# A change to a kernel

A Trainium2 kernel in raw Bass. Each change is traced through the code before it is run; then its result is given, and at the end why.

## The inputs

From the reference program:

~~~python
kernel_name = 'mk_dlrm_tower_d1_rec_r8_78c79f'
~~~

The reference program's inputs, by name, type and shape:

~~~text
dense_ctx: float32 [2048, 16]
ids: int32 [2048, 32]
tbl_0: float32 [1250, 64]
tbl_1: float32 [1250, 64]
tbl_2: float32 [125000, 64]
tbl_3: float32 [1250, 64]
tbl_4: float32 [1250, 64]
tbl_5: float32 [1250, 64]
tbl_6: float32 [1000, 64]
tbl_7: float32 [12500, 64]
tbl_8: float32 [1000, 64]
tbl_9: float32 [1000, 64]
tbl_10: float32 [1250, 64]
tbl_11: float32 [125000, 64]
tbl_12: float32 [125000, 64]
tbl_13: float32 [12500, 64]
tbl_14: float32 [12500, 64]
tbl_15: float32 [12500, 64]
tbl_16: float32 [12500, 64]
tbl_17: float32 [1000, 64]
tbl_18: float32 [1000, 64]
tbl_19: float32 [1250, 64]
tbl_20: float32 [1000, 64]
tbl_21: float32 [1250, 64]
tbl_22: float32 [1250, 64]
tbl_23: float32 [12500, 64]
tbl_24: float32 [1000, 64]
tbl_25: float32 [12500, 64]
tbl_26: float32 [1000, 64]
tbl_27: float32 [12500, 64]
tbl_28: float32 [1000, 64]
tbl_29: float32 [1000, 64]
tbl_30: float32 [1000, 64]
tbl_31: float32 [1000, 64]
W_top1: float32 [512, 512]
b_top1: float32 [512]
W_top2: float32 [512, 256]
b_top2: float32 [256]
W_top3: float32 [256, 1]
~~~

## The kernel

This version passes the check below. Parts that the changes do not touch are left out, as marked.

~~~python
from contextlib import ExitStack
import numpy as np
import concourse.bass as bass
from concourse import mybir
F32 = mybir.dt.float32
BF16 = mybir.dt.bfloat16
I32 = mybir.dt.int32
U32 = mybir.dt.uint32
ALU = mybir.AluOpType
ACT = mybir.ActivationFunctionType
AX = mybir.AxisListType
P = 128
BATCH = 2048
D = 64
TILES = BATCH // P
GROUPS = 4
GT = TILES // GROUPS
GB = GT * P
# ... lines 19 to 36 stand in the diff
PACKS_B = -(-(NSMALL - 2 * PACKS_A) // 2)
PACKS = PACKS_A + PACKS_B
NA, NB = 2 * PACKS_A, NSMALL - 2 * PACKS_A
SROWS = PACKS_A * QA + PACKS_B * QB
CA_COLS = NA * QA
SCOLS = CA_COLS + NB * QB
SCOLS_PAD = 2 * SROWS
# ... lines 44 to 51 stand in the diff
ONE = 3 * NSTREAM
assert FROWS <= FPAD
FEAT_BATCHES = [(0, GT), (GT, TILES - GT)]
FEAT_BANKS = [(0, 0, GT), (1, 0, GT), (0, GT, 6), (0, GT + 6, 6), (1, GT, 6), (1, GT + 6, 6)]
FEAT_NEEDS = [1, 2, 3, 3, 4, 4]
FEAT_BESIDE = {9: (2, 3), 12: (4, 5)}
DENSE = 16
H1, H2 = 512, 256
K1 = FIELDS * (FIELDS - 1) // 2 + DENSE
# ... lines 61 to 88 stand in the diff
    ctx = ExitStack()
    with ctx:
        def sb(name, shape, dt):
            return ctx.enter_context(nc.sbuf_tensor(name, shape, dt))
        def ps(name, shape, dt=F32):
# ... lines 94 to 117 stand in the diff
        rest = sb("rest", [P, SROWS], F32)
        parts = sb("parts", [P, 3, SCOLS_PAD], BF16)
        msums = sb("msums", [P, QM], F32)
# ... lines 121 to 136 stand in the diff
        prods = sb("prods", [P, TILES * QM], F32)
        prod = prods[:, 0:GT * SCOLS].rearrange("p (t c) -> p t c", t=GT)
        prodm = prods[:, :].rearrange("p (t q) -> p t q", t=TILES)
        s = sb("s", [P, TILES, FIELDS], F32)
        dense_sb = sb("dense_sb", [P, TILES, DENSE], F32)
        zT = sb("zT", [P, 2, KE, GB], F32)
        w1_sb = sb("w1_sb", [P, K1 // P, H1], F32)
        w2_sb = sb("w2_sb", [P, H1 // P, H2], F32)
        w3_sb = sb("w3_sb", [P, H2 // P], F32)
        b1_sb = sb("b1_sb", [P, MT1], F32)
        b2_sb = sb("b2_sb", [P, MT2], F32)
        y_sb = sb("y_sb", [P, TILES], F32)
        psD = ps("psD", [P, 3, 512])
        psL = ps("psL", [P, 2, 512])
        psZ = ps("psZ", [P, 1, 512])
        psH = ps("psH", [P, 2, 512])
        psY = psL[:, 0, 0:TILES]
        d_ids = sem("d_ids")
        d_q = sem("d_q")
# ... lines 156 to 167 stand in the diff
        chain = sem("chain")
        feat_ready = sem("feat_ready")
        featT_done = sem("featT_done")
        featT_copied = sem("featT_copied")
        dist_done = sem("dist_done")
        hot_done = sem("hot_done")
        small_summed = sem("small_summed")
        mid_summed = sem("mid_summed")
        parts_ready = sem("parts_ready")
# ... lines 177 to 183 stand in the diff
        zT_done = sem("zT_done")
        zT_copied = sem("zT_copied")
        h_done = sem("h_done")
        part_copied = sem("part_copied")
        h1_added = sem("h1_added")
        h1_ready = sem("h1_ready")
        h2_ready = sem("h2_ready")
        y_done = sem("y_done")
        y_copied = sem("y_copied")
        def z_bank(u, c):
            return psZ[:, 0, :] if u < GROUPS or c == 0 else psD[:, 0, :]
        block = ctx.enter_context(nc.Block())
        @block.sync
# ... lines 197 to 222 stand in the diff
            sp.wait_ge(d_out, 16)
        @block.gpsimd
        def _(pool):
            pool.memset(ident[:, :], 0.0).then_inc(ident_zero, 1)
            pool.memset(identb[:, :], 0.0).then_inc(ident_zero, 1)
            pool.wait_ge(ident_zero, 2)
            for m in (identb, ident):
# ... lines 230 to 255 stand in the diff
                act.activation((featAT, featBT)[which][:, t0 * P:(t0 + nt) * P],
                               psH[0:FPAD, i % 2, :].bitcast(BF16)[:, 0:nt * P], ACT.Copy).then_inc(featT_copied, 1)
            def indicator(dst, cols, tiles=None):
                nonlocal n
                act.wait_ge(dist_done, n + 1)
# ... lines 261 to 263 left out
                act.activation(dst, src, ACT.Relu, bias=1.0, scale=-1.0).then_inc(hot_done, 1)
                n += 1
            def small_hot(g, i):
# ... lines 267 to 280 stand in the diff
                    indicator(maskm[:, k % 2, (i - GROUPS) * GT:(i - GROUPS + 1) * GT, :], GT * QM, GT)
            def copy_zT(u, c):
                if u >= 2:
                    act.wait_ge(h_done, l1_done(u - 2))
                act.wait_ge(zT_done, u * KE + c + 1)
                act.activation(zT[:, u % 2, c, :], z_bank(u, c), ACT.Copy).then_inc(zT_copied, 1)
            def early_part(u):
                for m in range(MT1):
                    for k, i in mid_hots_beside(u, m):
                        mid_hot(k, i)
                    act.wait_ge(h_done, MT1 * u + m + 1)
                    act.activation(h1part[:, u, m, :], psH[:, (MT1 * u + m) % 2, :], ACT.Identity,
                                   bias=b1_sb[:, m:m + 1]).then_inc(part_copied, 1)
                    if u + 1 < GROUPS and m >= MT1 - KE:
                        copy_zT(u + 1, m - (MT1 - KE))
# ... lines 296 to 302 stand in the diff
                    small_hot(g, i)
            act.wait_ge(d_vec, 48)
            for c in range(KE):
# ... lines 306 to 311 stand in the diff
                for m in range(MT1):
                    act.wait_ge(h1_added, MT1 * g + m + 1)
                    act.activation(h1T[:, g % 2, m, :], h1T[:, g % 2, m, :], ACT.Relu).then_inc(h1_ready, 1)
                if g >= 1:
                    act.wait_ge(y_done, g)
                for m in range(MT2):
                    n_h = l1_done(GROUPS + g) + m
                    act.wait_ge(h_done, n_h + 1)
                    act.activation(h2T[:, m, :], psH[:, n_h % 2, :], ACT.Relu,
                                   bias=b2_sb[:, m:m + 1]).then_inc(h2_ready, 1)
                    if m == 0 and g + 1 < GROUPS:
                        for c in range(KE):
# ... lines 324 to 327 left out
        def _(dve):
            v = nc.vector
            done = [0]
            def link(ins):
                done[0] += 1
                ins.then_inc(chain, 1)
                dve.wait_ge(chain, done[0])
            for ft in (featA, featB):
                v.memset(ft[:, :, ONE:FPAD], 1.0)
            link(v.memset(parts[:, :, :], 0.0))
            dve.wait_ge(d_ids, 16)
            dve.wait_ge(d_q, 16)
            def features(ft, t0, nt):
                x, x1, x2 = (ft[:, t0:t0 + nt, i * NSTREAM:(i + 1) * NSTREAM] for i in range(3))
# ... lines 342 to 344 left out
                v.tensor_tensor(x2, sq, x1, ALU.subtract).then_inc(feat_ready, 1)
            for b, (t0, nt) in enumerate(FEAT_BATCHES):
                tt = slice(t0, t0 + nt)
# ... lines 348 to 350 left out
                link(v.scalar_tensor_tensor(out=tmp[0][:, tt, :], in0=raw, scalar=0.5, in1=rq_b, op0=ALU.add,
                                            op1=ALU.mult))
                link(v.tensor_scalar(tmp[1][:, tt, :], tmp[0][:, tt, :], -0.5, MAGIC, ALU.add, ALU.add))
                link(v.tensor_scalar_add(hi, tmp[1][:, tt, :], -MAGIC))
                features(featA, t0, nt)
                link(v.tensor_tensor(tmp[0][:, tt, :], hi, q_b, ALU.mult))
                link(v.tensor_tensor(featB[:, tt, 0:NSTREAM], raw, tmp[0][:, tt, :], ALU.subtract))
                features(featB, t0, nt)
            def halves(i, half):
                pp = slice(half * HALF, (half + 1) * HALF)
                na = 2 * QA * PACKS_A
                return (parts[pp, i, 0:na].rearrange("p (k h q) -> p k h q", h=2, q=QA)[:, :, half, :],
                        parts[pp, i, na:SCOLS_PAD].rearrange("p (k h q) -> p k h q", h=2, q=QB)[:, :, half, :])
            def small_rows(x, half):
                pp = slice(half * HALF, (half + 1) * HALF)
                na = QA * PACKS_A
                return (x[pp, 0:na].rearrange("p (k q) -> p k q", q=QA),
                        x[pp, na:SROWS].rearrange("p (k q) -> p k q", q=QB))
            def split_small():
                for i, src in ((0, sums), (1, rest)):
                    for half in (0, 1):
                        for ab in (0, 1):
                            last = v.tensor_copy(halves(i, half)[ab], small_rows(src, half)[ab])
                    link(last)
                    for half in (0, 1):
                        dst = small_rows(rest, half) if i == 0 else halves(2, half)
                        for ab in (0, 1):
                            last = v.tensor_tensor(dst[ab], small_rows(src, half)[ab], halves(i, half)[ab],
                                                   ALU.subtract)
                    if i == 0:
                        link(last)
# ... lines 382 to 463 stand in the diff
                n = l1_done(GROUPS + g) - MT1 + m
                dve.wait_ge(h_done, n + 1)
                if g == 0 and m == 0:
# ... lines 467 to 472 stand in the diff
                v.reduce_sum(sums[:, rr], small_sb[:, rr, :], axis=AX.X).then_inc(small_summed, 1)
            dve.wait_ge(small_summed, CHUNKS)
# ... lines 475 to 506 stand in the diff
        def _(pe):
            t_ = nc.tensor
            pe.wait_ge(ident_ready, 2)
            def feat_bank(i):
                which, t0, nt = FEAT_BANKS[i]
# ... lines 512 to 514 left out
                o = psH[0:FPAD, i % 2, :].bitcast(BF16)
                for t in range(nt):
                    last = t_.transpose(o[:, t * P:(t + 1) * P], (featA, featB)[which][:, t0 + t, :], identb[:, :])
                last.then_inc(featT_done, 1)
            nd = 0
            def dist_bank():
                nonlocal nd
                if nd >= 3:
                    pe.wait_ge(hot_done, nd - 2)
                nd += 1
                return psD[:, (nd - 1) % 3, :]
# ... lines 526 to 552 stand in the diff
                    c0, c1 = pack_span(k)
                    for i in range(3):
# ... lines 555 to 583 stand in the diff
                    last = t_.transpose(z_bank(u, c)[:, t * P:(t + 1) * P], z[:, t, c * P:(c + 1) * P], ident[:, :])
                last.then_inc(zT_done, 1)
            def h_bank_free(n):
# ... lines 587 to 589 left out
                if r < MT1 * GROUPS:
                    pe.wait_ge(part_copied, r + 1)
                    return
                g, i = divmod(r - MT1 * GROUPS, MT1 + MT2)
                if i < MT1:
                    pe.wait_ge(h1_added, g * MT1 + i + 1)
                else:
                    pe.wait_ge(h2_ready, g * MT2 + i - MT1 + 1)
            def layer1(u, m):
                n = l1_done(u) - MT1 + m
                h_bank_free(n)
                k0 = 0 if u < GROUPS else KE
                for c in range(KE):
                    pe.wait_ge(zT_copied, u * KE + c + 1)
                    last = t_.matmul(psH[:, n % 2, :], w1_sb[:, k0 + c, m * P:(m + 1) * P], zT[:, u % 2, c, :],
                                     start=(c == 0), stop=(c == KE - 1))
                last.then_inc(h_done, 1)
            def layer2(g, m):
                n = l1_done(GROUPS + g) + m
                h_bank_free(n)
                for c in range(MT1):
                    pe.wait_ge(h1_ready, MT1 * g + c + 1)
                    last = t_.matmul(psH[:, n % 2, :], w2_sb[:, c, m * P:(m + 1) * P], h1T[:, g % 2, c, :],
                                     start=(c == 0), stop=(c == MT1 - 1))
# ... lines 614 to 627 stand in the diff
            pe.wait_ge(featT_copied, 2)
            for i in range(NI):
                if i in FEAT_BESIDE:
                    for bank in FEAT_BESIDE[i]:
# ... lines 632 to 652 stand in the diff
            for g in range(GROUPS):
                for m in range(MT1):
                    for k, i in mid_hots_beside(g, m):
                        mid_dist(k, i)
                    layer1(g, m)
                    if g == 0 and m == 1:
                        for t in range(2, GT):
                            small_pick(2, t)
                    if g == 0 and m == 2:
                        for t in range(GT):
# ... lines 663 to 675 stand in the diff
                    layer1(GROUPS + g, m)
                    if m == 0 and g >= 1:
                        layer3(g - 1)
                layer2(g, 0)
                if g + 1 < GROUPS:
                    for c in range(KE):
                        transposes(GROUPS + g + 1, c)
                layer2(g, 1)
            layer3(GROUPS - 1)
def lookup_constants(bf16):
    q = np.array(Q, np.float32)
# ... lines 687 to 693 stand in the diff
                c[ONE, col] = 4.0
                continue
# ... lines 696 to 698 left out
            high = float(np.float32(k * k).astype(bf16))
# ... lines 700 to 703 left out
    for pack in range(PACKS):
        for half in (0, 1):
            f = 2 * pack + half
            f_hot += [f if f < NSMALL else None] * HALF
            k_hot += list(range(HALF))
    for m in range(NMID):
        f_hot += [NSMALL + m] * P
        k_hot += list(range(P))
    f_mask = [f for f in range(NSTREAM) for _ in range(Q[f])]
    k_mask = [k for f in range(NSTREAM) for k in range(Q[f])]
    return qconst, columns(f_hot, k_hot), columns(f_mask, k_mask)
def kernel(**inputs):
# ... lines 716 to 719 left out
    def arr(name):
        return np.asarray(inputs[name])
    def padded(f, parts, q):
        t = arr(f"tbl_{f}")
        full = np.zeros((parts * q, D), t.dtype)
        full[:t.shape[0]] = t
        return full.reshape(parts, q * D)
    qconst, hotc, maskc = lookup_constants(ml_dtypes.bfloat16)
    small = []
    for pack in range(PACKS):
        q = QA if pack < PACKS_A else QB
        pair = [padded(SMALL[f], HALF, q) if f < NSMALL else np.zeros((HALF, q * D), np.float32)
# ... lines 732 to 752 stand in the diff
    arrays["w2"] = arr("W_top2").reshape(MT1, P, H2).transpose(1, 0, 2)
    arrays["b2"] = arr("b_top2").reshape(MT2, P).T
    arrays["w3"] = arr("W_top3").reshape(MT2, P).T
    arrays = {k: np.ascontiguousarray(a) for k, a in arrays.items()}
    nc = _bacc.Bacc("TRN2", target_bir_lowering=False, num_devices=1)
    ap = {k: nc.dram_tensor(f"in_{k}", a.shape, _mybir.dt.from_np(a.dtype), kind="ExternalInput").ap()
# ... lines 759 to 765 stand in the diff
~~~

## The check

Each version is built for the chip and then run in the instruction-level simulator with its race detector on. The run must end, and the outputs must be finite and agree with the reference within bounds. A version can fail by a data race, a semaphore race, a deadlock, NaN or inf, wrong values, a read of memory that it has not written, or a refusal by the build. The simulator fills memory that was never written with NaN and refuses most reads of bytes that still belong to an earlier tile. The race detector takes semaphore waits and drains, with what follows from them, as order. Queue order serves between TensorE's matmuls and transposes, except in the row-tile case below; on another engine it does not order a compute instruction's write after an earlier compute instruction's read, whatever the distance. It also counts as data races, when nothing orders them, two engines on one PSUM bank and 32-partition quadrant, reads included; two matmuls from different row tiles of one tiling mode into one bank and quadrant; and two Pool instructions in which different Q7 cores both read or both write the same 16 partitions, the cores being counted from each operand's start partition. A wait on an engine's compute instruction covers its earlier compute instructions. Most reads of SBUF or PSUM bytes last written under another tensor's name are refused, padding included.

## Change 1, to the kernel above

~~~diff
--- before.py
+++ after.py
@@ -19,18 +19,15 @@
 ROWS = [1250, 1250, 125000, 1250, 1250, 1250, 1000, 12500, 1000, 1000, 1250, 125000, 125000, 12500, 12500,
         12500, 12500, 1000, 1000, 1250, 1000, 1250, 1250, 12500, 1000, 12500, 1000, 12500, 1000, 1000, 1000, 1000]
 FIELDS = len(ROWS)
-NMID = 3
 SMALL = sorted((f for f in range(FIELDS) if ROWS[f] < 2000), key=lambda f: -ROWS[f])
 MIDDLE = [f for f in range(FIELDS) if 2000 <= ROWS[f] < 20000]
 LARGE = [f for f in range(FIELDS) if ROWS[f] >= 20000]
-GATHERED = LARGE + MIDDLE[NMID:]
-NSMALL = len(SMALL)
+NSMALL, NBIG, NMID = len(SMALL), len(LARGE), len(MIDDLE)
 NSTREAM = NSMALL + NMID
-NFIRST = 2
-NLAST = len(GATHERED) - NFIRST
-ORDER = SMALL + GATHERED[:NFIRST] + MIDDLE[:NMID - 1] + GATHERED[NFIRST:] + [MIDDLE[NMID - 1]]
-MID0 = NSMALL + NFIRST
-LAST0 = MID0 + NMID - 1
+ORDER = SMALL + LARGE + MIDDLE
+BIG0 = NSMALL
+MID0 = NSMALL + NBIG
+assert (NSMALL, NBIG, NMID) == (21, 3, 8)
 HALF = P // 2
 QA, QB = 20, 16
 PACKS_A = -(-sum(ROWS[f] > HALF * QB for f in SMALL) // 2)
@@ -44,8 +41,11 @@
 CHUNKS = 4
 CROWS = SROWS // CHUNKS
 QM = -(-12500 // P)
-SLOT = QM * D
-assert SROWS == 2 * QM and SROWS % CHUNKS == 0 and QA * HALF >= 1250 and QB * HALF >= 1000
+DH = D // 2
+SLOT = QM * DH
+NSLOT = 4
+assert SROWS == 2 * QM and CROWS * D == SLOT and SLOT // 2 <= 2048
+assert QA * HALF >= 1250 and QB * HALF >= 1000
 Q = [QA] * NA + [QB] * NB + [QM] * NMID
 FROWS = 3 * NSTREAM + 2
 FPAD = 96
@@ -61,28 +61,45 @@
 EARLY = K1 // 2
 KE = EARLY // P
 MT1, MT2 = H1 // P, H2 // P
-EARLY_J = next(j for j in range(FIELDS) if DENSE + (j + 1) * j // 2 >= EARLY)
-assert EARLY_J == NSMALL + 1 and K1 == 512 and KE == 2 and NMID == 3
 MAGIC = 1.5 * 2.0 ** 23
-def pair_col(j):
-    return DENSE + j * (j - 1) // 2
+def early_columns():
+    c = [(i, 10 + j) for i in range(10) for j in range(10)]
+    for a in (0, 10):
+        c += [(a + i, a + 5 + j) for i in range(5) for j in range(5)]
+    for d in range(1, 5):
+        c += [(5 * b + i, 5 * b + i + d) for b in range(4) for i in range(5 - d)]
+    c += [(i, 20) for i in range(20)]
+    c += [(i, 21) for i in range(21)]
+    return c + [(i, 22) for i in range(9)]
+def late_columns():
+    c = [(i, 22) for i in range(9, 22)] + [(i, 23) for i in range(23)]
+    c += [(i, MID0 + m) for m in range(NMID - 1) for i in range(MID0)]
+    c += [(24 + i, 27 + j) for i in range(3) for j in range(3)]
+    for d in (1, 2):
+        c += [(24 + 3 * b + i, 24 + 3 * b + i + d) for b in range(2) for i in range(3 - d)]
+    c += [(i, 30) for i in range(24, 30)]
+    return c + [(i, 31) for i in range(31)]
+C_RECT, C_SQ, C_DIAG, C_20, C_21, C_22 = 16, 116, 166, 206, 226, 247
+L_23, L_MID, L_RECT, L_DIAG, L_30, L_31 = 13, 36, 204, 213, 219, 225
+assert len(early_columns()) + DENSE == EARLY and len(late_columns()) == K1 - EARLY
+assert len(set(early_columns() + late_columns())) == K1 - DENSE
 def pack_span(k):
     if k < PACKS_A:
         return 2 * QA * k, 2 * QA * (k + 1)
     a = CA_COLS + 2 * QB * (k - PACKS_A)
     return a, min(a + 2 * QB, SCOLS)
-HOT_ORDER = [("small", g) for g in range(GROUPS)] + [("mid", k) for k in range(NMID)]
-PICK_ORDER = [("small", g) for g in range(GROUPS)] + [("mid", k) for k in range(NMID)]
-def hot_before(item):
-    return sum((PACKS + GT) if kind == "small" else 2 * GROUPS for kind, _ in HOT_ORDER[:HOT_ORDER.index(item)])
-def hot_after(item):
-    return hot_before(item) + ((PACKS + GT) if item[0] == "small" else 2 * GROUPS)
-def picks_after(item):
-    return GROUPS * (PICK_ORDER.index(item) + 1)
+NI = PACKS + GT
+SMALL_HOTS = GROUPS * NI
+SMALL_PICKS = TILES
+AHEAD = 40
+def mid_hots(k):
+    return SMALL_HOTS + 2 * GROUPS * k
+def mid_picks(k):
+    return SMALL_PICKS + GROUPS * k
 def mid_hots_beside(g, m):
-    k = (0, 1, NMID, 2)[g]
-    return [(k, i) for i in (2 * m, 2 * m + 1)] if k < NMID else []
-MID_PICKS = {(2, 1): 0, (2, 2): 1, (3, 3): 2}
+    return [(g, 2 * m), (g, 2 * m + 1)]
+MID_PICKS = {(1, 3): 0, (2, 3): 1, (3, 3): 2}
+PICKED_EARLY = len(MID_PICKS)
 def l1_done(u):
     return MT1 * (u + 1) if u < GROUPS else MT1 * GROUPS + (MT1 + MT2) * (u - GROUPS) + MT1
 def dlrm_tower(nc, dense, ids, qconst, hotc, maskc, small, mids, big, w1, b1, w2, b2, w3, out):
@@ -94,24 +111,25 @@
             return ctx.enter_context(nc.psum_tensor(name, shape, dt))
         def sem(name):
             return ctx.enter_context(nc.semaphore(name))
-        slots = sb("slots", [P, 2, SLOT], F32)
-        lot = sb("lot", [P, 2 * SLOT], F32)
+        slots = sb("slots", [P, NSLOT, SLOT], F32)
+        lot = sb("lot", [P, CHUNKS * SLOT], F32)
         small_sb = lot[:, :].rearrange("p (r d) -> p r d", d=D)
         h1part = lot[:, 0:MT1 * BATCH].rearrange("p (u m b) -> p u m b", u=GROUPS, m=MT1)
         h1T = lot[:, MT1 * BATCH:MT1 * BATCH + 2 * MT1 * GB].rearrange("p (u m b) -> p u m b", u=2, m=MT1)
         n_ft = TILES * FPAD // 2
-        featA, featB = (slots[:, 1, i * n_ft:(i + 1) * n_ft].bitcast(BF16).rearrange(
+        featA, featB = (slots[:, NSLOT - 1, i * n_ft:(i + 1) * n_ft].bitcast(BF16).rearrange(
             "p (t f) -> p t f", t=TILES) for i in (0, 1))
         n_id = TILES * NSTREAM
-        tmp = [slots[:, 0, i * n_id:(i + 1) * n_id].rearrange("p (t f) -> p t f", t=TILES) for i in range(3)]
-        h2T = slots[:, 1, 0:MT2 * GB].rearrange("p (m b) -> p m b", m=MT2)
-        zL = slots[:, 1, MT2 * GB:MT2 * GB + GT * EARLY].rearrange("p (t k) -> p t k", t=GT)
+        tmp = [slots[:, NSLOT - 1, 2 * n_ft + i * n_id:2 * n_ft + (i + 1) * n_id].rearrange(
+            "p (t f) -> p t f", t=TILES) for i in range(3)]
+        assert 2 * n_ft + 3 * n_id <= SLOT
+        h2T = slots[:, 0, 0:MT2 * GB].rearrange("p (m b) -> p m b", m=MT2)
         ids_sb = sb("ids_sb", [P, TILES, FIELDS], I32)
         q_sb = sb("q_sb", [P, 2, NSTREAM], F32)
         featAT = sb("featAT", [FPAD, BATCH], BF16)
         featBT = sb("featBT", [FPAD, BATCH], BF16)
-        hotc_sb = sb("hotc_sb", [FROWS, (PACKS + NMID) * P], BF16)
-        maskc_sb = sb("maskc_sb", [FROWS, SCOLS + NMID * QM], BF16)
+        hotc_sb = sb("hotc_sb", [FPAD, (PACKS + NMID) * P], BF16)
+        maskc_sb = sb("maskc_sb", [FPAD, SCOLS + NMID * QM], BF16)
         ident = sb("ident", [P, P], F32)
         identb = sb("identb", [P, P], BF16)
         sums = sb("sums", [P, SROWS], F32)
@@ -121,16 +139,13 @@
         mparts = sb("mparts", [P, 2, 3, QM], BF16)
         n_hot = PACKS * GB // 2
         area = sb("area", [P, 2 * n_hot], F32)
-        hot_at = (0, n_hot, 2 * SLOT - 2 * n_hot, 2 * SLOT - n_hot)
+        hot_at = (0, n_hot, CHUNKS * SLOT - 2 * n_hot, CHUNKS * SLOT - n_hot)
         assert hot_at[2] >= (GROUPS - 1) * MT1 * GB
         hots = [(area, area, lot, lot)[g][:, hot_at[g]:hot_at[g] + n_hot].bitcast(BF16).rearrange(
             "p (k b) -> p k b", k=PACKS) for g in range(GROUPS)]
         zE = area[:, 0:TILES * EARLY].rearrange("p (t k) -> p t k", t=TILES)
-        n_row = GT * NLAST * D
-        rows_even = sb("rows_even", [P, GT * NLAST, D], F32)
-        rows_odd = area[:, TILES * EARLY:TILES * EARLY + n_row].rearrange("p (r d) -> p r d", d=D)
-        rows = [rows_even, rows_odd]
-        rows_first = sb("rows_first", [P, TILES * NFIRST, D], F32)
+        zL = area[:, TILES * EARLY:TILES * EARLY + GT * EARLY].rearrange("p (t k) -> p t k", t=GT)
+        rows = sb("rows", [P, NBIG, TILES, D], F32)
         hotm = sb("hotm", [P, 2, BATCH], BF16)
         masks = sb("masks", [P, 2, GT, SCOLS], BF16)
         maskm = sb("maskm", [P, 2, TILES, QM], BF16)
@@ -156,12 +171,12 @@
         d_const = sem("d_const")
         d_dense = sem("d_dense")
         d_small = [sem(f"d_small{c}") for c in range(CHUNKS)]
-        d_mid = [sem(f"d_mid{k}") for k in range(NMID)]
+        d_half = [sem(f"d_half{i}") for i in range(NSLOT)]
+        d_sum = [sem(f"d_sum{i}") for i in range(NSLOT)]
         d_w1 = sem("d_w1")
         d_w2 = sem("d_w2")
         d_vec = sem("d_vec")
-        d_first = [sem(f"d_first{h}") for h in (0, 1)]
-        d_rows = [sem(f"d_rows{g}") for g in range(GROUPS)]
+        d_big = [[sem(f"d_big{f}_{g}") for g in range(GROUPS)] for f in range(NBIG)]
         d_out = sem("d_out")
         ident_zero = sem("ident_zero")
         ident_ready = sem("ident_ready")
@@ -177,7 +192,6 @@
         mparts_ready = sem("mparts_ready")
         picked = sem("picked")
         taken = sem("taken")
-        rows_summed = sem("rows_summed")
         zE_ready = sem("zE_ready")
         zL_body = sem("zL_body")
         zL_ready = sem("zL_ready")
@@ -197,26 +211,22 @@
         def _(sp):
             sp.dma_start(ids_sb[:, :, :], ids).then_inc(d_ids, 16)
             sp.dma_start(q_sb[:, :, :], qconst).then_inc(d_q, 16)
-            sp.dma_start(hotc_sb[:, :], hotc).then_inc(d_const, 16)
-            sp.dma_start(maskc_sb[:, :], maskc).then_inc(d_const, 16)
             for c in range(CHUNKS):
-                n = CROWS * D
-                sp.dma_start(lot[:, c * n:(c + 1) * n], small[:, c * n:(c + 1) * n]).then_inc(d_small[c], 16)
-            sp.wait_ge(featT_done, len(FEAT_BANKS))
+                sp.dma_start(lot[:, c * SLOT:(c + 1) * SLOT],
+                             small[:, c * SLOT:(c + 1) * SLOT]).then_inc(d_small[c], 16)
             for k in range(NMID):
-                if k == 1:
-                    sp.wait_ge(d_first[0], 16 * TILES // 2 * NFIRST)
-                    sp.wait_ge(d_first[1], 16 * TILES // 2 * NFIRST)
-                if k >= 2:
-                    sp.wait_ge(mid_summed, k - 1)
-                sp.dma_start(slots[:, k % 2, :], mids[k]).then_inc(d_mid[k], 16)
+                if k == NSLOT - 1:
+                    sp.wait_ge(featT_done, len(FEAT_BANKS))
+                if k >= NSLOT:
+                    sp.wait_ge(mid_summed, k - NSLOT + 1)
+                sp.dma_start(slots[:, k % NSLOT, :], mids[k][:, 0, :]).then_inc(d_half[k % NSLOT], 16)
                 if k == 0:
                     sp.dma_start(dense_sb[:, :, :], dense).then_inc(d_dense, 16)
                     sp.dma_start(b1_sb[:, :], b1).then_inc(d_vec, 16)
                     sp.dma_start(b2_sb[:, :], b2).then_inc(d_vec, 16)
                     sp.dma_start(w3_sb[:, :], w3).then_inc(d_vec, 16)
                     sp.dma_start(w1_sb[:, :, :], w1).then_inc(d_w1, 16)
-                if k == 2:
+                if k == NSLOT:
                     sp.dma_start(w2_sb[:, :, :], w2).then_inc(d_w2, 16)
             sp.wait_ge(y_copied, 1)
             sp.dma_start(out, y_sb[:, :]).then_inc(d_out, 16)
@@ -230,26 +240,45 @@
                 pool.affine_select(out=m[:, :], in_=m[:, :], compare_op=ALU.not_equal, fill=1.0, base=0,
                                    pattern=[[-1, P]], channel_multiplier=1).then_inc(ident_ready, 1)
             pool.wait_ge(d_ids, 16)
-            def gather(dst, f, t, landed):
+            def gather(f, t):
                 pool.indirect_dma_start(
-                    out=dst, out_offset=None, in_=big[f],
+                    out=rows[:, f, t, :], out_offset=None, in_=big[f],
                     in_offset=bass.IndirectOffsetOnAxis(
                         ap=ids_sb[:, t, NSTREAM + f:NSTREAM + f + 1].bitcast(U32), axis=0),
-                ).then_inc(landed, 16)
+                ).then_inc(d_big[f][t // GT], 16)
+            def add_half_rows(k):
+                i = k % NSLOT
+                pool.wait_ge(d_half[i], 16 * (k // NSLOT + 1))
+                pool.dma_start(slots[:, i, :].rearrange("p (a c) -> p a c", a=2),
+                               mids[k][:, 1, :].rearrange("p (a c) -> p a c", a=2),
+                               accum_op=ALU.add).then_inc(d_sum[i], 16)
+            for f in (0, 1):
+                for t in range(TILES // 2):
+                    gather(f, t)
+            for t in range(TILES // 2, TILES // 2 + GT):
+                gather(0, t)
+            add_half_rows(0)
+            add_half_rows(1)
+            pool.wait_ge(picked, SMALL_PICKS)
+            add_half_rows(2)
+            for t in range(TILES // 2 + GT, TILES):
+                gather(0, t)
+            for t in range(TILES // 2, TILES):
+                gather(1, t)
+            add_half_rows(3)
             for t in range(TILES):
-                for f in range(NFIRST):
-                    gather(rows_first[:, t * NFIRST + f, :], f, t, d_first[t // (TILES // 2)])
-            for g in range(GROUPS):
-                if g == 1:
-                    pool.wait_ge(picked, picks_after(("small", 1)))
-                if g >= 2:
-                    pool.wait_ge(rows_summed, g - 1)
-                for t in range(GT):
-                    for f in range(NLAST):
-                        gather(rows[g % 2][:, t * NLAST + f, :], NFIRST + f, g * GT + t, d_rows[g])
+                gather(2, t)
+                if t == 5:
+                    add_half_rows(4)
+                if t == 11:
+                    add_half_rows(5)
+            for k in range(6, NMID):
+                add_half_rows(k)
         @block.scalar
         def _(act):
             n = 0
+            act.dma_start(hotc_sb[:, :], hotc).then_inc(d_const, 16)
+            act.dma_start(maskc_sb[:, :], maskc).then_inc(d_const, 16)
             def copy_feat(i):
                 which, t0, nt = FEAT_BANKS[i]
                 act.wait_ge(featT_done, i + 1)
@@ -267,14 +296,14 @@
                 if g == 2 and i == 0:
                     act.wait_ge(small_summed, CHUNKS)
                 if g >= 2 and i == PACKS:
-                    act.wait_ge(taken, picks_after(("small", g - 2)))
+                    act.wait_ge(taken, GT * (g - 1))
                 if i < PACKS:
                     indicator(hots[g][:, i, :], GB)
                 else:
                     indicator(masks[:, g % 2, i - PACKS, :], SCOLS)
             def mid_hot(k, i):
                 if k >= 2 and i == 0:
-                    act.wait_ge(taken, picks_after(("mid", k - 2)))
+                    act.wait_ge(taken, mid_picks(k - 1))
                 if i < GROUPS:
                     indicator(hotm[:, k % 2, i * GB:(i + 1) * GB], GB)
                 else:
@@ -296,7 +325,7 @@
             for i in (0, 1):
                 copy_feat(i)
             for g in range(GROUPS):
-                for i in range(PACKS + GT):
+                for i in range(NI):
                     if g == 0 and i in FEAT_BESIDE:
                         for bank in FEAT_BESIDE[i]:
                             copy_feat(bank)
@@ -306,6 +335,9 @@
                 copy_zT(0, c)
             for g in range(GROUPS):
                 early_part(g)
+            for k in range(GROUPS, NMID):
+                for i in range(2 * GROUPS):
+                    mid_hot(k, i)
             for c in range(KE):
                 copy_zT(GROUPS, c)
             for g in range(GROUPS):
@@ -382,82 +414,103 @@
                     else:
                         last.then_inc(parts_ready, 1)
             def small_take(g):
-                dve.wait_ge(hot_done, hot_after(("small", g)))
+                dve.wait_ge(hot_done, NI * (g + 1))
                 for t in range(GT):
-                    n = picks_after(("small", g)) - GT + t
+                    n = g * GT + t
                     dve.wait_ge(picked, n + 1)
                     v.tensor_tensor(prod[:, t, :], psL[:, n % 2, 0:SCOLS], masks[:, g % 2, t, :],
                                     ALU.mult).then_inc(taken, 1)
-                dve.wait_ge(taken, picks_after(("small", g)))
+                dve.wait_ge(taken, GT * (g + 1))
                 tt = slice(g * GT, (g + 1) * GT)
                 v.reduce_sum(s[:, tt, 0:NA], prod[:, :, 0:CA_COLS].rearrange("p t (f q) -> p t f q", q=QA),
                              axis=AX.X)
                 link(v.reduce_sum(s[:, tt, NA:NSMALL],
                                   prod[:, :, CA_COLS:SCOLS].rearrange("p t (f q) -> p t f q", q=QB), axis=AX.X))
             def mid_sums(k):
-                dve.wait_ge(d_mid[k], 16)
-                v.reduce_sum(msums[:, :], slots[:, k % 2, :].rearrange("p (r d) -> p r d", d=D),
+                ms = msums[:, :]
+                dve.wait_ge(d_sum[k % NSLOT], 16 * (k // NSLOT + 1))
+                v.reduce_sum(ms, slots[:, k % NSLOT, :].rearrange("p (r d) -> p r d", d=DH),
                              axis=AX.X).then_inc(mid_summed, 1)
                 dve.wait_ge(mid_summed, k + 1)
                 if k >= 2:
-                    dve.wait_ge(picked, picks_after(("mid", k - 2)))
+                    dve.wait_ge(picked, mid_picks(k - 1))
                 mrest = rest[:, 0:QM]
-                link(v.tensor_copy(mparts[:, k % 2, 0, :], msums[:, :]))
-                link(v.tensor_tensor(mrest, msums[:, :], mparts[:, k % 2, 0, :], ALU.subtract))
+                link(v.tensor_copy(mparts[:, k % 2, 0, :], ms))
+                link(v.tensor_tensor(mrest, ms, mparts[:, k % 2, 0, :], ALU.subtract))
                 link(v.tensor_copy(mparts[:, k % 2, 1, :], mrest))
                 v.tensor_tensor(mparts[:, k % 2, 2, :], mrest, mparts[:, k % 2, 1, :],
                                 ALU.subtract).then_inc(mparts_ready, 1)
+            def mid_product(k, g):
+                n = mid_picks(k) + g
+                tt = slice(g * GT, (g + 1) * GT)
+                dve.wait_ge(picked, n + 1)
+                v.tensor_tensor(prodm[:, tt, :], psL[:, n % 2, 0:GT * QM].rearrange("p (t q) -> p t q", t=GT),
+                                maskm[:, k % 2, tt, :], ALU.mult).then_inc(taken, 1)
             def mid_take(k):
-                dve.wait_ge(hot_done, hot_after(("mid", k)))
+                dve.wait_ge(hot_done, mid_hots(k + 1))
                 for g in range(GROUPS):
-                    n = picks_after(("mid", k)) - GROUPS + g
-                    dve.wait_ge(picked, n + 1)
+                    mid_product(k, g)
+                dve.wait_ge(taken, mid_picks(k + 1))
+                link(v.reduce_sum(s[:, :, MID0 + k:MID0 + k + 1], prodm, axis=AX.X))
+            def last_take():
+                k = NMID - 1
+                dve.wait_ge(hot_done, mid_hots(k + 1))
+                for g in range(GROUPS):
+                    mid_product(k, g)
+                    dve.wait_ge(taken, mid_picks(k) + g + 1)
                     tt = slice(g * GT, (g + 1) * GT)
-                    v.tensor_tensor(prodm[:, tt, :], psL[:, n % 2, 0:GT * QM].rearrange("p (t q) -> p t q", t=GT),
-                                    maskm[:, k % 2, tt, :], ALU.mult).then_inc(taken, 1)
-                    if k == NMID - 1:
-                        dve.wait_ge(taken, n + 1)
-                        link(v.reduce_sum(s[:, tt, FIELDS - 1:FIELDS], prodm[:, tt, :], axis=AX.X))
-                        if g == 0:
-                            late_pairs(0, FIELDS - 1, FIELDS, zL_ready)
-                if k < NMID - 1:
-                    dve.wait_ge(taken, picks_after(("mid", k)))
-                    link(v.reduce_sum(s[:, :, MID0 + k:MID0 + k + 1], prodm, axis=AX.X))
-            def first_rows(h):
-                n_t = TILES // 2
-                dve.wait_ge(d_first[h], 16 * n_t * NFIRST)
-                link(v.reduce_sum(s[:, h * n_t:(h + 1) * n_t, NSMALL:MID0],
-                                  rows_first[:, h * n_t * NFIRST:(h + 1) * n_t * NFIRST, :].rearrange(
-                                      "p (t f) d -> p t f d", t=n_t), axis=AX.X))
-            def last_rows(g):
-                dve.wait_ge(d_rows[g], 16 * GT * NLAST)
-                v.reduce_sum(s[:, g * GT:(g + 1) * GT, LAST0:FIELDS - 1],
-                             rows[g % 2][:, :, :].rearrange("p (t f) d -> p t f d", t=GT),
-                             axis=AX.X).then_inc(rows_summed, 1)
-                dve.wait_ge(rows_summed, g + 1)
-            def early_z(h):
-                n_t = TILES // 2
-                tt = slice(h * n_t, (h + 1) * n_t)
-                if h == 0:
-                    dve.wait_ge(d_dense, 16)
+                    link(v.reduce_sum(s[:, tt, FIELDS - 1:FIELDS], prodm[:, tt, :], axis=AX.X))
+                    if g == 0:
+                        late_last(0)
+            def big_rows(f, g0, g1):
+                for g in range(g0, g1):
+                    dve.wait_ge(d_big[f][g], 16 * GT)
+                tt = slice(g0 * GT, g1 * GT)
+                link(v.reduce_sum(s[:, tt, BIG0 + f:BIG0 + f + 1], rows[:, f, tt, :], axis=AX.X))
+            def outer(dst, tt, i0, ni, j0, nj):
+                nt = tt.stop - tt.start
+                return v.tensor_tensor(dst.rearrange("p t (i j) -> p t i j", j=nj),
+                                       s[:, tt, i0:i0 + ni].unsqueeze(3).to_broadcast([P, nt, ni, nj]),
+                                       s[:, tt, j0:j0 + nj].unsqueeze(2).to_broadcast([P, nt, ni, nj]), ALU.mult)
+            def by_one(dst, tt, i0, ni, j):
+                nt = tt.stop - tt.start
+                return v.tensor_tensor(dst, s[:, tt, i0:i0 + ni],
+                                       s[:, tt, j:j + 1].to_broadcast([P, nt, ni]), ALU.mult)
+            def diagonal(dst, tt, i0, nb, b, d):
+                x = s[:, tt, i0:i0 + nb * b].rearrange("p t (k i) -> p t k i", i=b)
+                return v.tensor_tensor(dst.rearrange("p t (k i) -> p t k i", i=b - d),
+                                       x[:, :, :, 0:b - d], x[:, :, :, d:b], ALU.mult)
+            def early_small(tt):
                 v.tensor_copy(zE[:, tt, 0:DENSE], dense_sb[:, tt, :])
-                for j in range(1, EARLY_J + 1):
-                    n_i = min(j, EARLY - pair_col(j))
-                    last = v.tensor_tensor(zE[:, tt, pair_col(j):pair_col(j) + n_i], s[:, tt, 0:n_i],
-                                           s[:, tt, j:j + 1].to_broadcast([P, n_t, n_i]), ALU.mult)
-                last.then_inc(zE_ready, 1)
-            def late_pairs(g, j0, j1, ready):
+                outer(zE[:, tt, C_RECT:C_SQ], tt, 0, 10, 10, 10)
+                outer(zE[:, tt, C_SQ:C_SQ + 25], tt, 0, 5, 5, 5)
+                outer(zE[:, tt, C_SQ + 25:C_DIAG], tt, 10, 5, 15, 5)
+                c = C_DIAG
+                for d in range(1, 5):
+                    diagonal(zE[:, tt, c:c + 4 * (5 - d)], tt, 0, 4, 5, d)
+                    c += 4 * (5 - d)
+                by_one(zE[:, tt, C_20:C_21], tt, 0, 20, 20)
+            def early_big(tt):
+                by_one(zE[:, tt, C_21:C_22], tt, 0, 21, 21)
+                by_one(zE[:, tt, C_22:EARLY], tt, 0, 9, 22).then_inc(zE_ready, 1)
+            def late_body(g):
                 tt = slice(g * GT, (g + 1) * GT)
-                for j in range(j0, j1):
-                    i0 = max(0, EARLY - pair_col(j))
-                    c = pair_col(j) + i0 - EARLY
-                    last = v.tensor_tensor(zL[:, :, c:c + j - i0], s[:, tt, i0:j],
-                                           s[:, tt, j:j + 1].to_broadcast([P, GT, j - i0]), ALU.mult)
-                last.then_inc(ready, 1)
+                by_one(zL[:, :, 0:L_23], tt, 9, 13, 22)
+                by_one(zL[:, :, L_23:L_MID], tt, 0, 23, 23)
+                v.tensor_tensor(zL[:, :, L_MID:L_RECT].rearrange("p t (j i) -> p t j i", i=MID0),
+                                s[:, tt, MID0:FIELDS - 1].unsqueeze(3).to_broadcast([P, GT, NMID - 1, MID0]),
+                                s[:, tt, 0:MID0].unsqueeze(2).to_broadcast([P, GT, NMID - 1, MID0]), ALU.mult)
+                outer(zL[:, :, L_RECT:L_DIAG], tt, 24, 3, 27, 3)
+                diagonal(zL[:, :, L_DIAG:L_DIAG + 4], tt, 24, 2, 3, 1)
+                diagonal(zL[:, :, L_DIAG + 4:L_30], tt, 24, 2, 3, 2)
+                by_one(zL[:, :, L_30:L_31], tt, 24, 6, 30).then_inc(zL_body, 1)
+            def late_last(g):
+                tt = slice(g * GT, (g + 1) * GT)
+                by_one(zL[:, :, L_31:EARLY], tt, 0, 31, 31).then_inc(zL_ready, 1)
             def late_z(g):
                 dve.wait_ge(zT_done, KE * (GROUPS + g))
-                late_pairs(g, EARLY_J, FIELDS - 1, zL_body)
-                late_pairs(g, FIELDS - 1, FIELDS, zL_ready)
+                late_body(g)
+                late_last(g)
             def add_half(g, m):
                 if g >= 2 and m == 0:
                     dve.wait_ge(h_done, l1_done(GROUPS + g - 2) + MT2)
@@ -467,6 +520,7 @@
                     dve.wait_ge(part_copied, MT1 * GROUPS)
                 v.tensor_tensor(h1T[:, g % 2, m, :], psH[:, n % 2, :], h1part[:, g, m, :],
                                 ALU.add).then_inc(h1_added, 1)
+            first, second = slice(0, TILES // 2), slice(TILES // 2, TILES)
             for c in range(CHUNKS):
                 dve.wait_ge(d_small[c], 16)
                 rr = slice(c * CROWS, (c + 1) * CROWS)
@@ -475,32 +529,34 @@
             split_small()
             small_take(0)
             small_take(1)
-            first_rows(0)
-            early_z(0)
-            mid_sums(0)
+            dve.wait_ge(d_dense, 16)
+            early_small(first)
+            big_rows(0, 0, 2)
+            big_rows(1, 0, 2)
+            early_big(first)
             small_take(2)
             small_take(3)
-            first_rows(1)
-            early_z(1)
-            last_rows(0)
+            early_small(second)
+            mid_sums(0)
+            big_rows(0, 2, 4)
+            big_rows(1, 2, 4)
+            early_big(second)
             mid_sums(1)
             mid_take(0)
-            mid_take(1)
-            late_pairs(0, EARLY_J, FIELDS - 1, zL_body)
             for k in range(2, NMID):
                 mid_sums(k)
-                mid_take(k)
+                mid_take(k - 1)
+                if k == NMID - 2:
+                    big_rows(2, 0, 4)
+            late_body(0)
+            last_take()
             for g in range(GROUPS):
                 if 1 <= g < GROUPS - 2:
                     late_z(g + 1)
                 for m in range(MT1):
                     add_half(g, m)
-                    if g == 0 and m == 0:
-                        last_rows(1)
                     if g == 0 and m == 1:
                         late_z(1)
-                if g + 2 < GROUPS:
-                    last_rows(g + 2)
                 if g == GROUPS - 2:
                     late_z(GROUPS - 1)
         @block.tensor
@@ -526,27 +582,27 @@
             def small_dist(g, i):
                 o = dist_bank()
                 if i < PACKS:
-                    t_.matmul(o, hotc_sb[:, i * P:(i + 1) * P], featAT[0:FROWS, g * GB:(g + 1) * GB],
+                    t_.matmul(o, hotc_sb[:, i * P:(i + 1) * P], featAT[:, g * GB:(g + 1) * GB],
                               start=True, stop=True).then_inc(dist_done, 1)
                 else:
                     c = (g * GT + i - PACKS) * P
-                    t_.matmul(o[:, 0:SCOLS], featBT[0:FROWS, c:c + P], maskc_sb[:, 0:SCOLS],
+                    t_.matmul(o[:, 0:SCOLS], featBT[:, c:c + P], maskc_sb[:, 0:SCOLS],
                               start=True, stop=True).then_inc(dist_done, 1)
             def mid_dist(k, i):
                 o = dist_bank()
                 if i < GROUPS:
                     t_.matmul(o, hotc_sb[:, (PACKS + k) * P:(PACKS + k + 1) * P],
-                              featAT[0:FROWS, i * GB:(i + 1) * GB], start=True, stop=True).then_inc(dist_done, 1)
+                              featAT[:, i * GB:(i + 1) * GB], start=True, stop=True).then_inc(dist_done, 1)
                 else:
                     for t in range(GT):
                         c = ((i - GROUPS) * GT + t) * P
-                        last = t_.matmul(o[:, t * QM:(t + 1) * QM], featBT[0:FROWS, c:c + P],
+                        last = t_.matmul(o[:, t * QM:(t + 1) * QM], featBT[:, c:c + P],
                                          maskc_sb[:, SCOLS + k * QM:SCOLS + (k + 1) * QM], start=True, stop=True)
                     last.then_inc(dist_done, 1)
             def small_pick(g, t):
                 if t == 0:
-                    pe.wait_ge(hot_done, hot_before(("small", g)) + PACKS)
-                n = picks_after(("small", g)) - GT + t
+                    pe.wait_ge(hot_done, NI * g + PACKS)
+                n = g * GT + t
                 if n >= 2:
                     pe.wait_ge(taken, n - 1)
                 for k in range(PACKS):
@@ -555,29 +611,29 @@
                         last = t_.matmul(psL[:, n % 2, c0:c1], hots[g][:, k, t * P:(t + 1) * P],
                                          parts[:, i, c0:c1], start=(i == 0), stop=(i == 2))
                 last.then_inc(picked, 1)
-            def mid_pick(k, g):
-                if g == 0:
-                    pe.wait_ge(hot_done, hot_before(("mid", k)) + GROUPS)
-                    pe.wait_ge(mparts_ready, k + 1)
-                n = picks_after(("mid", k)) - GROUPS + g
-                pe.wait_ge(taken, n - 1)
-                for t in range(GT):
-                    c = (g * GT + t) * P
-                    for i in range(3):
-                        last = t_.matmul(psL[:, n % 2, t * QM:(t + 1) * QM], hotm[:, k % 2, c:c + P],
-                                         mparts[:, k % 2, i, :], start=(i == 0), stop=(i == 2))
-                last.then_inc(picked, 1)
+            def mid_pick(k):
+                pe.wait_ge(hot_done, mid_hots(k) + GROUPS)
+                pe.wait_ge(mparts_ready, k + 1)
+                for g in range(GROUPS):
+                    n = mid_picks(k) + g
+                    pe.wait_ge(taken, n - 1)
+                    for t in range(GT):
+                        c = (g * GT + t) * P
+                        for i in range(3):
+                            last = t_.matmul(psL[:, n % 2, t * QM:(t + 1) * QM], hotm[:, k % 2, c:c + P],
+                                             mparts[:, k % 2, i, :], start=(i == 0), stop=(i == 2))
+                    last.then_inc(picked, 1)
             def transposes(u, c):
                 z = zE[:, u * GT:(u + 1) * GT, :] if u < GROUPS else zL
-                if u == 2 and c == 0:
-                    pe.wait_ge(zE_ready, 2)
+                if u < GROUPS and c == 0:
+                    pe.wait_ge(zE_ready, u // 2 + 1)
                 if u >= GROUPS:
                     pe.wait_ge(zL_body if c == 0 else zL_ready, u - GROUPS + 1)
                 n = u * KE + c
                 if u > GROUPS or (u == GROUPS and c == 0):
                     pe.wait_ge(zT_copied, n - 1 if u > GROUPS else n)
                 elif u == GROUPS:
-                    pe.wait_ge(hot_done, hot_after(HOT_ORDER[-1]))
+                    pe.wait_ge(hot_done, mid_hots(NMID))
                 elif n >= 1:
                     pe.wait_ge(zT_copied, n)
                 for t in range(GT):
@@ -614,14 +670,13 @@
                 last.then_inc(h_done, 1)
             def layer3(g):
                 if g == 0:
-                    pe.wait_ge(taken, picks_after(("mid", NMID - 1)))
+                    pe.wait_ge(taken, mid_picks(NMID))
                 pe.wait_ge(h2_ready, MT2 * (g + 1))
                 for t in range(GT):
                     for c in range(MT2):
                         last = t_.matmul(psY[:, g * GT + t:g * GT + t + 1], h2T[:, c, t * P:(t + 1) * P],
                                          w3_sb[:, c:c + 1], start=(c == 0), stop=(c == MT2 - 1))
                 last.then_inc(y_done, 1)
-            NI = PACKS + GT
             feat_bank(0)
             feat_bank(1)
             pe.wait_ge(d_const, 32)
@@ -632,21 +687,13 @@
                         feat_bank(bank)
                 small_dist(0, i)
             pe.wait_ge(featT_copied, len(FEAT_BANKS))
-            for i in range(NI):
-                small_dist(1, i)
-            for i in range(PACKS):
-                small_dist(2, i)
+            for n_d in range(NI, AHEAD):
+                small_dist(*divmod(n_d, NI))
             pe.wait_ge(parts_ready, 1)
-            for t in range(GT):
-                small_pick(0, t)
-            for t in range(GT):
-                small_pick(1, t)
-                small_dist(2, PACKS + t)
-            for i in range(NI):
-                small_dist(3, i)
-            small_pick(2, 0)
-            small_pick(2, 1)
-            pe.wait_ge(zE_ready, 1)
+            for n_p in range(2 * GT + 2):
+                small_pick(*divmod(n_p, GT))
+                for n_d in (AHEAD + 2 * n_p, AHEAD + 2 * n_p + 1):
+                    small_dist(*divmod(n_d, NI))
             pe.wait_ge(d_w1, 16)
             for c in range(KE):
                 transposes(0, c)
@@ -663,13 +710,16 @@
                             small_pick(3, t)
                     if g + 1 < GROUPS and m >= MT1 - KE:
                         transposes(g + 1, m - (MT1 - KE))
-                    if g == GROUPS - 1 and m == MT1 - 1:
-                        transposes(GROUPS, 0)
                     if (g, m) in MID_PICKS:
-                        for i in range(GROUPS):
-                            mid_pick(MID_PICKS[g, m], i)
+                        mid_pick(MID_PICKS[g, m])
+            for k in range(GROUPS, NMID):
+                for i in range(2 * GROUPS):
+                    mid_dist(k, i)
+                    if i == GROUPS - 1:
+                        mid_pick(k - 1)
+            mid_pick(NMID - 1)
             pe.wait_ge(d_w2, 16)
-            for c in range(1, KE):
+            for c in range(KE):
                 transposes(GROUPS, c)
             for g in range(GROUPS):
                 for m in range(MT1):
@@ -687,7 +737,7 @@
     qconst = np.ascontiguousarray(np.broadcast_to(np.stack([q, 1.0 / q])[None], (P, 2, NSTREAM)), np.float32)
     def columns(field_of, k_of):
         n = len(k_of)
-        c = np.zeros((FROWS, n), np.float32)
+        c = np.zeros((FPAD, n), np.float32)
         for col in range(n):
             f, k = field_of[col], k_of[col]
             if f is None:
@@ -732,21 +782,19 @@
                 for f in (2 * pack, 2 * pack + 1)]
         small.append(np.concatenate(pair))
     first = [i * (2 * FIELDS - 1 - i) // 2 for i in range(FIELDS)]
-    n_pairs = K1 - DENSE
-    rows = list(range(n_pairs, K1))
-    for j in range(1, FIELDS):
-        for i in range(j):
-            a, b = sorted((ORDER[i], ORDER[j]))
-            rows.append(first[a] + b - a - 1)
+    rows = list(range(K1 - DENSE, K1))
+    for i, j in early_columns() + late_columns():
+        a, b = sorted((ORDER[i], ORDER[j]))
+        rows.append(first[a] + b - a - 1)
     arrays = {
         "dense": arr("dense_ctx").reshape(P, TILES, DENSE),
-        "ids": arr("ids")[:, SMALL + MIDDLE[:NMID] + GATHERED].reshape(P, TILES, FIELDS),
+        "ids": arr("ids")[:, SMALL + MIDDLE + LARGE].reshape(P, TILES, FIELDS),
         "qconst": qconst, "hotc": hotc, "maskc": maskc,
         "small": np.concatenate(small, axis=1),
     }
     for k in range(NMID):
-        arrays[f"mid{k}"] = padded(MIDDLE[k], P, QM)
-    for n, f in enumerate(GATHERED):
+        arrays[f"mid{k}"] = padded(MIDDLE[k], P, QM).reshape(P, QM, 2, DH).transpose(0, 2, 1, 3).reshape(P, 2, SLOT)
+    for n, f in enumerate(LARGE):
         arrays[f"big{n}"] = arr(f"tbl_{f}")
     arrays["w1"] = arr("W_top1")[rows].reshape(K1 // P, P, H1).transpose(1, 0, 2)
     arrays["b1"] = arr("b_top1").reshape(MT1, P).T
@@ -759,7 +807,7 @@
           for k, a in arrays.items()}
     out = nc.dram_tensor("out_y", (P, TILES), _mybir.dt.float32, kind="ExternalOutput").ap()
     dlrm_tower(nc, ap["dense"], ap["ids"], ap["qconst"], ap["hotc"], ap["maskc"], ap["small"],
-               [ap[f"mid{k}"] for k in range(NMID)], [ap[f"big{n}"] for n in range(len(GATHERED))],
+               [ap[f"mid{k}"] for k in range(NMID)], [ap[f"big{n}"] for n in range(NBIG)],
                ap["w1"], ap["b1"], ap["w2"], ap["b2"], ap["w3"], out)
     r = _run(nc, [{f"in_{k}": a for k, a in arrays.items()}], core_ids=[0])
     return np.asarray(r.results[0]["out_y"]).reshape(BATCH, 1)
~~~

### Trace

1. Hunks in order.
 - Constants: NMID becomes 8, NBIG 3, ORDER changes. SLOT = QM * DH, NSLOT = 4, and new column maps, NI, AHEAD and mid_hots/mid_picks appear.
 - Buffers: slots, lot, featA/B and tmp (slot 3), h2T (slot 0), hotc/maskc (FPAD rows), zL (in area), rows.
 - Semaphores: d_half, d_sum and d_big arrive; rows_summed, d_mid, d_first and d_rows go.
 - SP: half-row loads into four slots.
 - Pool: gathers plus accumulating DMAs.
 - ACT: constant loads, `taken` thresholds, and mid hots for k from 4 to 7.
 - DVE: mid_sums, last_take, big_rows, outer/by_one/diagonal, and a new sequence.
 - PE: full 96-row dist matmuls, mid_pick, and an interleaved pick/dist loop with AHEAD.
 - Host: FPAD rows, W_top1 row order, ids order, split mids.

2. Sizes. ROWS has 21 small, 3 large and 8 middle fields. Nine small fields exceed 1024 rows, so PACKS_A = 5, PACKS_B = 6, PACKS = 11 and NI = 15. SROWS = 100 + 96 = 196 = 2 * 98. CROWS * D = 49 * 64 = 3136 = 98 * 32 = SLOT. SCOLS = 200 + 176 = 376. NSTREAM = 29 and FROWS = 89 <= 96. The asserts hold.

3. Does SBUF still fit?
 - slots 50176 + lot 50176 = 100352.
 - ids 2048, q 232, featAT/BT 8192, hotc 4864, maskc 2320, ident pair 768: 118776.
 - sums and rest 1568, parts 2352, msums 392, mparts 1176, area 22528: 146792.
 - rows 12288, hotm 8192, masks 6016, maskm 6272, prods 6272: 185832.
 - s 2048, dense 1024, zT 8192, w1 8192, w2 4096, vectors and y about 96: 209480.
 
 The Trainium skill's SBUF page gives about 208 KiB usable, 212992 bytes. About 3500 remain, and the growth over the earlier version is about 252 bytes. It fits.

4. Are aliased regions safe? In slot 3, features take 1536 floats and tmp 3 * 464 = 1392, 2928 in all, under 3136. SP waits `featT_done, len(FEAT_BANKS)` at k = 3 before overwriting it. zL sits at 4096..5120 of area, inside hots[1] (2816..5632). DVE reaches it after small_take(1), which waits for picks 0 to 7, so PE's reads are complete. hots[2] starts at 6912, above 6144, as the assert demands.

5. Are the 96-row matmuls reading defined data? `v.memset(ft[:, :, ONE:FPAD], 1.0)` fills feature columns 87..95, and the host's `np.zeros((FPAD, n))` defines the table rows. Rows 89..95 therefore contribute 1 * 0.

6. Half-row accumulation. Pool waits `d_half[i]` at 16 * (k // 4 + 1) before adding into the slot. The k = 4 load waits for mid_summed >= 1, and mid_sums(0) waited for d_sum[0] >= 16. So neither semaphore ever has two DMAs in flight. Accumulation is issued from Pool, the SWDGE side, which the Trainium skill's DMA page requires. The two-half view has rows of 1568 elements.

7. The new PE loop replaces an order in which picks 0..3 all came before any mask dist of group 2:

 `for n_d in range(NI, AHEAD): small_dist(*divmod(n_d, NI))`
 `for n_p in range(2 * GT + 2): small_pick(...)` followed by dists AHEAD + 2 * n_p and the next.

 Dists 0..39 are issued first. Dist 39 is (2, 9), a pack. Its bank wait is hot_done >= 37, and ACT's first 41 hots (indices 0..40) carry no wait on `taken`; group 2 at i = 0 waits only for small_summed. DVE raises that before it needs any pick. So PE reaches the loop once parts_ready is 1.

8. First trips by hand, with dist_bank's `if nd >= 3: pe.wait_ge(hot_done, nd - 2)`:
 - n_p = 0: pick 0, dist 40 = (2, 10) waits hot_done 38, dist 41 = (2, 11) waits 39.
 - n_p = 1: pick 1, dist 42 waits 40, dist 43 waits 41. Hot indices 0..40 suffice.
 - n_p = 2: pick 2 waits taken >= 1, which DVE gives after pick 0. Dist 44 = (2, 14) waits hot_done >= 42, so hot index 41 must be complete.

9. Can hot index 41 complete at that point? Groups start at 0, 15, 30, so index 41 is g = 2, i = 11 = PACKS. There ACT executes `if g >= 2 and i == PACKS: act.wait_ge(taken, GT * (g - 1))`, that is taken >= 4. Only DVE increments taken, one per product. The fourth product sits behind `dve.wait_ge(picked, n + 1)` with n = 3, so picked >= 4 is needed. PE has issued picks 0, 1 and 2 only. Pick 3 belongs to n_p = 3, behind dists 44 and 45 in PE's instruction stream.

10. Is there an escape? nd is exactly 44: 15 dists for group 0, 25 up to AHEAD, then four in the loop, with no mid_dist before. hot_done rises once per indicator, in ACT's order, and ACT holds at 41 completed. The left-out indicator lines stand between its dist_done wait and its single increment; the wait on taken comes before indicator is called, in printed code. TensorE's reorder window moves only weight loads, and nothing carries pick 3 past a wait of its own queue. The cycle is closed: PE waits hot_done 42 (has 41), ACT waits taken 4 (has 3), DVE waits picked 4 (has 3).

11. Later n_p trips and a middle region, were the cycle absent: n_p = 9 issues dists 58 and 59, completing 60 = SMALL_HOTS. mid_dist for k = 0..3 gives 32 more and k = 4..7 the last 32, matching mid_hots(8) = 124. mid_pick(k - 1) follows the fourth dist of k, while ACT's mid_hot(k, 0) waits taken >= mid_picks(k - 1), the takes of k - 2. That part advances.

12. Column counts: early 100 + 50 + 40 + 20 + 21 + 9 = 240, plus 16 gives 256. Late 13 + 23 + 168 + 9 + 6 + 6 + 31 = 256. The offsets C_* and L_* agree, and the host rows follow the same lists. No value fault shows.

13. Weighing: space, aliases, accumulating DMAs and column maps close. The three-engine cycle at dist 44 does not depend on timing, since each threshold is one short and every supplier is behind a blocked instruction. The forecast is a hang during the small-table picks, before any output is written.

Verdict before the run: it deadlocks (chance of passing: 3 in 100).

### Result

The version was refused by the build.

~~~text
AssertionError: dma_start(accum_op=add): each DMA descriptor would accumulate 3136 source elements, over the DGE compute engine's limit of 2048 (NEURON_ISA_TPB_DMA_MAX_CCE_ELEMENT); on TRN2 such a descriptor aborts, hangs or returns wrong sums. Pass max_dma_last_dim=8192 (bytes) or smaller to split the rows.
  line 809, in kernel: dlrm_tower(nc, ap["dense"], ap["ids"], ap["qconst"], ap["hotc"], ap["maskc"], ap["small"],
  line 234, in dlrm_tower: @block.gpsimd
  line 260, in _: add_half_rows(0)
  line 252, in add_half_rows: pool.dma_start(slots[:, i, :].rearrange("p (a c) -> p a c", a=2),
~~~

## Trying a fix

The message refuses an accumulating descriptor of 3136 elements, limit 2048. `SLOT = QM * DH` is 98 * 32 = 3136, one partition's contiguous row. Step 6 counts 1568 because `add_half_rows` views it as `"p (a c) -> p a c", a=2`; both sides stay contiguous, so the view likely folds back. The assert on `SLOT // 2` proves nothing about descriptors. The change added this call; all eight additions share it. A repair has to split inside the DMA, which one argument there does: 6272 bytes are 1568 floats, exactly half a row.

Behind it stands the deadlock of steps 8 to 10: dist 44 needs hot index 41, hence four takes, before pick 3 is issued. `AHEAD = 38` puts pick 3 first; a short loop restores dists 58 and 59.

~~~diff
--- before.py
+++ after.py
@@ -92,5 +92,5 @@
 SMALL_HOTS = GROUPS * NI
 SMALL_PICKS = TILES
-AHEAD = 40
+AHEAD = 38
 def mid_hots(k):
     return SMALL_HOTS + 2 * GROUPS * k
@@ -252,5 +252,5 @@
                 pool.dma_start(slots[:, i, :].rearrange("p (a c) -> p a c", a=2),
                                mids[k][:, 1, :].rearrange("p (a c) -> p a c", a=2),
-                               accum_op=ALU.add).then_inc(d_sum[i], 16)
+                               accum_op=ALU.add, max_dma_last_dim=6272).then_inc(d_sum[i], 16)
             for f in (0, 1):
                 for t in range(TILES // 2):
@@ -695,4 +695,6 @@
                 for n_d in (AHEAD + 2 * n_p, AHEAD + 2 * n_p + 1):
                     small_dist(*divmod(n_d, NI))
+            for n_d in range(AHEAD + 2 * (2 * GT + 2), SMALL_HOTS):
+                small_dist(*divmod(n_d, NI))
             pe.wait_ge(d_w1, 16)
             for c in range(KE):
~~~

Each descriptor should carry 1568 elements. Dists 42 and 43 now follow pick 2 and need at most hot_done 41; dist 44 follows pick 3. Dist 59 needs index 56 and eight takes, after pick 9. The count still ends at 60, so later bank waits hold. Remaining risks are whether the byte limit acts after the view is folded, and a further fault in this large change that neither failure let show. Chance of passing: 77 in 100.

The patched version passed the check.

The run confirms that `max_dma_last_dim=6272` gets through the build with the two-half view kept, and that the whole patch passes; the patched version was not run on a chip. It cures the fault. The cycle never ran, so no run tests the `AHEAD` hunks alone. PE gives up two dists of lead. The forecast's "neither failure" counts two, but one failure had been run. The try's "has to split inside the DMA" is too strict: two accumulating DMAs of 1568 elements per partition each would also keep the limit, with the waits on `d_sum` raised to count both. The assert `SLOT // 2 <= 2048` remains untied to the literal 6272.

## Why change 1 failed

The deciding rule is that one accumulating DMA descriptor may cover at most 2048 source elements; the Trainium skill's DMA page gives the same CCE maximum for trn2. Before the change no DMA accumulated: `sp.dma_start(slots[:, k % 2, :], mids[k])` only copied.

The second rule is that PE must issue a pick before any dist whose bank wait needs a hot held back until that pick is taken. Formerly all four picks of group 0 preceded the first mask dist of group 2.

On a chip. The build refuses this version, so no program exists and nothing reaches a chip.

The trace in hindsight. Step 6 went wrong. It ended with "The two-half view has rows of 1568 elements" and took the view for the descriptor length. It asked only about the engine and the semaphores, never about an accumulate limit. Step 2 said "The asserts hold" without asking what the bound of 2048 protects. That assert, the 2048 on the DMA page and the contiguity of both halves were the clues.

Steps 7 to 10 describe a separate cycle, which was not run, because the build stopped first. Recounted, steps 8 to 10 hold. In the patched version dists 38 to 43 precede pick 3, and dist 43 needs `hot_done` 41, which ACT reaches without a wait on `taken`. Step 13 was false where it said that the accumulating DMAs close, and it forecast this hang although a build refusal precedes any execution.

To carry over. When a change adds an accumulating DMA, compare the contiguous run common to both sides with the 2048-element limit. A rearrange that splits a row into adjacent halves does not show that the descriptors are split, so look for an explicit cap such as `max_dma_last_dim`.
